# A change to a kernel

A Trainium2 kernel in raw Bass. Each change is traced through the code before it is run; then its result is given, and at the end why.

## The inputs

The reference program's inputs, by name, type and shape:

~~~text
x: float32 [32, 64, 256]
cond_1024: float32 [32, 256]
L0_cond_W: float32 [256, 512]
L0_cond_b: float32 [256]
L0_cond_alpha: float32 [256]
L0_ffn_W_A: float32 [8, 64, 256]
L0_ffn_W_B: float32 [8, 512, 64]
L0_ffn_W_up: float32 [8, 512, 256]
L0_ffn_W_down: float32 [8, 256, 512]
L1_cond_Wx: float32 [256, 256]
L1_cond_Wh: float32 [256, 256]
L1_cond_b: float32 [256]
L1_ffn_w1: float32 [1024, 256]
L1_ffn_w2: float32 [256, 1024]
~~~

## The kernel

This version passes the check below. Parts that the changes do not touch are left out, as marked.

~~~python
import numpy as np
import concourse.bass as bass
from concourse import mybir
from contextlib import ExitStack
F32 = mybir.dt.float32
F16 = mybir.dt.float16
I32 = mybir.dt.int32
ALU = mybir.AluOpType
ACT = mybir.ActivationFunctionType
AXX = mybir.AxisListType.X
P = 128
BATCH, STEPS, D = 32, 64, 256
KT = D // P
E, R, F = 8, 64, 512
FT = F // P
HID = 4 * D
HT = HID // P
NTOK = BATCH * STEPS
TILES = NTOK // P
SPT = P // BATCH
STILES = 2 * NTOK // P + E - 1
BIG = 3.0e38
EPS = 1e-5
ROUND = 1536.0
def live(t, count=TILES):
    return not isinstance(t, int) or 0 <= t < count
def later(n):
    return not isinstance(n, int) or n >= 1
def adaln_ffn(nc, x_fm, x_tm, h0_fm, w0, b0, alpha, wa, wb, wup, wdn, w1c, b1c, w1, w2, out):
    hs_dram = nc.dram_tensor("hs_rows", (NTOK, 2 * D), F16, kind="Internal").ap()
    y_dram = nc.dram_tensor("y_rows", (STILES * P, D), F32, kind="Internal").ap()
    ctx = ExitStack()
    with ctx:
        def sb(name, shape, dt=F32):
            return ctx.enter_context(nc.sbuf_tensor(name, shape, dt))
        def sem(name):
            return ctx.enter_context(nc.semaphore(name))
        ident = sb("ident", [P, P], F16)
        ones = sb("ones", [P, P], F16)
        before = sb("before", [P, P], F16)
# ... lines 41 to 47 left out
        z_hi = sb("z_hi", [P, KT, NTOK], F16)
# ... lines 49 to 56 left out
        stage = [sb(f"stage{i}", [P, 4096]) for i in range(2)]
        rows = stage[1][:, :].rearrange("p (t d) -> p t d", t=TILES)
        wa_s = sb("wa_s", [P, 2, KT, E, P], F16)
        wb_s = sb("wb_s", [P, E, F], F16)
        wup_s = sb("wup_s", [P, 2, KT, E, F], F16)
        wdn_s = sb("wdn_s", [P, 2, FT, E, D], F16)
# ... lines 63 to 85 left out
        both = sb("both", [P, E, TILES], F16)
# ... lines 87 to 99 left out
        slot_hi = sb("slot_hi", [P, 2, TILES])
        slot_lo = sb("slot_lo", [P, 2, TILES])
        le = sb("le", [P, STILES, E])
        tile_exp = sb("tile_exp", [P, STILES])
        tile_exp_i = sb("tile_exp_i", [P, STILES], I32)
        token_of = sb("token_of", [P, STILES], I32)
        root = sb("root", [P, 2, TILES])
        root_q = sb("root_q", [P, 2, TILES])
# ... lines 108 to 110 left out
        xs = [sb(f"xs{i}", [P, 2 * D], F16) for i in range(2)]
        xt = [sb(f"xt{i}", [P, 2, KT, P], F16) for i in range(2)]
        gh_s = sb("gh_s", [P, 2, P], F16)
        silu = sb("silu", [P, FT, P])
        act = sb("act", [P, FT, P])
        act_hi = [sb(f"act_hi{i}", [P, FT, P], F16) for i in range(2)]
        act_lo = [sb(f"act_lo{i}", [P, FT, P], F16) for i in range(2)]
        xa = sb("xa", [P, D])
        x1_s = sb("x1_s", [P, 2, D], F16)
        x1t = sb("x1t", [P, 2, KT, P], F16)
# ... lines 121 to 141 left out
        bank = [ctx.enter_context(nc.psum_tensor(f"bank{i}", [P, 512], F32)) for i in range(8)]
        def fm(b, n=KT):
            return bank[b][:, 0:n * P].rearrange("p (k t) -> p k t", k=n)
        def fm16(b, n):
            return bank[b][:, 0:n * P // 2].bitcast(F16).rearrange("p (k t) -> p k t", k=n)
        s_const = sem("s_const")
        s_in = sem("s_in")
        s_z = [sem(f"s_z{i}") for i in range(4)]
        s_rows = sem("s_rows")
        s_stage = [sem(f"s_stage{i}") for i in range(2)]
        s_free = sem("s_free")
        s_w0 = sem("s_w0")
        s_pool = sem("s_pool")
        s_zs = sem("s_zs")
# ... lines 156 to 185 left out
        xt_ready = sem("xt_ready")
        gh_mm = sem("gh_mm")
        gh_hi_r = sem("gh_hi_r")
        gh_lo_r = sem("gh_lo_r")
        g_mm = sem("g_mm")
        silu_r = sem("silu_r")
        act_r = sem("act_r")
        act_hi_r = sem("act_hi_r")
        act_lo_r = sem("act_lo_r")
        y_mm = sem("y_mm")
        y_out = sem("y_out")
        y_st = [sem(f"y_st{i}") for i in range(2)]
        s_wsum = sem("s_wsum")
# ... lines 199 to 228 left out
        waited = sem("waited")
        block = ctx.enter_context(nc.Block())
        UPE = E * F
        def staged():
            st = lambda c, n: stage[c % 2][:, 0:n]
            lst = []
            lst.append(("wa", [(stage[0][:, 0:KT * E * R].rearrange("p (k n) -> p k n", k=KT),
                                wa.rearrange("(k p) n -> p k n", p=P))]))
            lst.append(("wb", [(stage[1][0:R, :], wb), (stage[1][R:P, :], wb)]))
            for k in range(KT):
                lst.append(("up", [(st(k, UPE), wup[k * P:(k + 1) * P, :])]))
            for k in range(2):
                lst.append(("dn", [(st(k, 4096).rearrange("p (k n) -> p k n", k=2),
                                    wdn[2 * k * P:(2 * k + 2) * P, :].rearrange("(k p) n -> p k n", p=P))]))
            return lst
        @block.sync
        def _(sp):
            sp.dma_start(wrec[:, 0:2], w0.rearrange("m (k p) n -> p m k n", p=P)).then_inc(s_in, 16)
            for c in range(2):
                for r in (0, 32):
                    sp.dma_start(bias_f[r:r + 1, c, :], (b0, b1c)[c].rearrange("(a n) -> a n", a=1)).then_inc(s_in, 16)
            sp.dma_start(h0[:, :, :], h0_fm.rearrange("(k p) b -> p k b", p=P)).then_inc(s_in, 16)
            with nc.allow_non_contiguous_dma(reason="two numbers per partition"):
                sp.dma_start(leak_in[:, :], alpha.rearrange("(k p) -> p k", p=P)).then_inc(s_in, 16)
            zq = NTOK // 4
            for c in range(4):
                sp.dma_start(z[:, :, c * zq:(c + 1) * zq],
                             x_fm[:, c * zq:(c + 1) * zq].rearrange("(k p) t -> p k t", p=P)).then_inc(s_z[c], 16)
                if c == 0:
                    for dst, src in staged()[0][1]:
                        sp.dma_start(dst, src).then_inc(s_stage[0], 16)
                    for dst, src in staged()[1][1]:
                        sp.dma_start(dst, src).then_inc(s_stage[1], 16)
            sp.dma_start(wrec[:, 2:4], w1c.rearrange("m (k p) n -> p m k n", p=P)).then_inc(s_rows, 16)
            for n, (_, loads) in enumerate(staged()):
                if n >= 2:
                    sp.wait_ge(s_free, n - 1)
                    for dst, src in loads:
                        sp.dma_start(dst, src).then_inc(s_stage[n % 2], 16)
            def store_rows(tile, par):
                sp.wait_ge(rows_out, tile + 1)
                sp.dma_start(hs_dram[bass.ds(tile * P, P), :], hs_out[par][:, :]).then_inc(rows_st[par], 16)
            store_rows(0, 0)
            with sp.Fori(0, (TILES - 2) // 2) as i:
                store_rows(2 * i + 1, 1)
                store_rows(2 * i + 2, 0)
            store_rows(TILES - 1, 1)
            sp.wait_ge(s_wts, 1)
            sp.dma_start(stage[0][:, 0:KT * HID].rearrange("p (k n) -> p k n", k=KT),
                         w1.rearrange("(k p) n -> p k n", p=P)).then_inc(s_stage[0], 16)
            sp.dma_start(stage[0][:, KT * HID:2 * KT * HID].rearrange("p (k n) -> p k n", k=HT),
                         w2.rearrange("(k p) n -> p k n", p=P)).then_inc(s_stage[0], 16)
            sp.dma_start(rows, x_tm.rearrange("(t p) d -> p t d", p=P)).then_inc(s_rows, 16)
            def store_y(j, par):
                sp.wait_ge(y_out, j + 1)
                sp.dma_start(y_dram[bass.ds(j * P, P), :], y_sb[par][:, :]).then_inc(y_st[par], 16)
            with sp.Fori(0, STILES // 2) as i:
                store_y(2 * i, 0)
                store_y(2 * i + 1, 1)
            store_y(STILES - 1, 0)
            def store_out(tile, par):
                sp.wait_ge(out_ready, tile + 1)
                sp.dma_start(out[bass.ds(tile * P, P), :], out_sb[par][:, :]).then_inc(out_st[par], 16)
            with sp.Fori(0, TILES // 2) as i:
                store_out(2 * i, 0)
                store_out(2 * i + 1, 1)
            sp.wait_ge(out_st[0], 16 * TILES // 2)
            sp.wait_ge(out_st[1], 16 * TILES // 2)
        @block.gpsimd
        def _(pool):
            own = [0]
            def then_wait(ins):
                own[0] += 1
                ins.then_inc(s_pool, 1)
                pool.wait_ge(s_pool, own[0])
            zq = TILES // 4
            def split_z(tile):
                cols = slice(tile * P, (tile + 1) * P)
                then_wait(pool.tensor_copy(z_hi[:, :, cols], z[:, :, cols]))
                pool.tensor_tensor(z_lo[:, :, cols], z[:, :, cols], z_hi[:, :, cols], ALU.subtract).then_inc(s_zs, 1)
            pool.memset(ident[:, :], 0.0).then_inc(s_pool, 1)
            pool.memset(before[:, :], 1.0).then_inc(s_pool, 1)
            pool.memset(ones[:, :], 1.0)
# ... lines 312 to 319 left out
                    pool.wait_ge(s_z[0], 16)
                split_z(tile)
            def split(hi, lo, src):
                then_wait(pool.tensor_copy(hi, src))
                return pool.tensor_tensor(lo, src, hi, ALU.subtract)
            pool.wait_ge(s_stage[0], 16)
            src = stage[0][:, 0:KT * E * R].rearrange("p (k e r) -> p k e r", k=KT, e=E)
            for k in range(KT):
                then_wait(pool.tensor_copy(wa_s[:, 0, k, :, 0:R], src[:, k]))
                then_wait(pool.tensor_tensor(wa_s[:, 1, k, :, 0:R], src[:, k], wa_s[:, 0, k, :, 0:R], ALU.subtract))
            for k in range(KT):
                for part in range(2):
                    ins = pool.tensor_copy(wa_s[:, part, k, :, R:P], wa_s[:, part, k, :, 0:R])
            ins.then_inc(s_wa, 1)
            pool.wait_ge(s_wa, 1)
            pool.sem_inc(s_free, 1)
            for tile in range(2, TILES):
                if tile % zq == 0:
                    pool.wait_ge(s_z[tile // zq], 16)
                split_z(tile)
            pool.wait_ge(s_stage[1], 32)
            then_wait(pool.tensor_copy(wb_s[:, :, :], stage[1][:, :].rearrange("p (e f) -> p e f", e=E)))
            then_wait(pool.tensor_tensor(wb_s[R:P, :, :], stage[1][R:P, :].rearrange("p (e f) -> p e f", e=E),
                                         wb_s[R:P, :, :], ALU.subtract))
            pool.sem_inc(s_free, 1)
            for k in range(KT):
                pool.wait_ge(s_stage[k], 32 if k == 0 else 48)
                src = stage[k][:, 0:UPE].rearrange("p (e f) -> p e f", e=E)
                then_wait(split(wup_s[:, 0, k], wup_s[:, 1, k], src))
                pool.sem_inc(s_free, 1)
            for k in range(2):
                pool.wait_ge(s_stage[k], 48 if k == 0 else 64)
                src = stage[k][:, :].rearrange("p (k e f) -> p k e f", k=2, e=E)
                for t in range(2):
                    then_wait(split(wdn_s[:, 0, 2 * k + t], wdn_s[:, 1, 2 * k + t], src[:, t]))
            pool.sem_inc(s_wts, 1)
            pool.iota(iota_slot[:, :], pattern=[[1, P]], base=0, channel_multiplier=0,
# ... lines 357 to 411 left out
            def quantise_hidden(t, par):
                pool.wait_ge(qs_ready, t + 1)
                if live(t - 1):
                    pool.wait_ge(hqt_mm, t)
                pool.sem_inc(waited, 1)
                pool.tensor_scalar(hq[:, :], hid[par][:, :], quant2[par][:, :], ROUND, ALU.mult, ALU.add
                                   ).then_inc(hq_ready, 1)
            def tanh_tile(k, par):
                if live(k + 1):
                    split_x1(k + 1)
                if live(k + 2):
                    gather_y(k + 2, par)
                if live(k - 2):
                    quantise_hidden(k - 2, par)
# ... lines 426 to 436 left out
        def _(sc):
            sc.wait_ge(s_h0, 1)
            sc.activation(warm[:, 0:1], leak[:, 0, 0:1], ACT.Sigmoid)
            def square(k, half):
                if half == 0:
                    sc.wait_ge(gate_mm, k)
                    if live(k - 2):
                        sc.wait_ge(score_done, k - 1)
                cols = slice(half * 256, (half + 1) * 256)
                sc.activation(sq[:, cols], bank[2][:, cols], ACT.Square).then_inc(sq_done, 1)
            def gate_tile(k, par):
                for s in range(SPT):
# ... lines 449 to 452 left out
                    sc.wait_ge(v_ready, n + 1)
                    sc.activation(h_hi[par][:, :, cols], v[:, :, :], ACT.Tanh).then_inc(hi_ready, 1)
                    sc.activation(h32[:, :, :], v[:, :, :], ACT.Tanh).then_inc(h_ready, 1)
                    if live(k - 1) and s >= 2:
# ... lines 457 to 467 left out
            sc.activation(mixw[:, 0, :], diff[:, :], ACT.Sigmoid)
            sc.activation(mixw[:, 1, :], diff[:, :], ACT.Sigmoid, scale=-1.0).then_inc(s_mix, 1)
            sc.activation(warm[:, 1:2], leak[:, 0, 0:1], ACT.Silu)
            def y_tile(j, par):
                sc.wait_ge(y_mm, j + 1)
                if live(j - 2, STILES):
                    sc.wait_ge(y_st[par], 8 * (j - par))
                sc.activation(y_sb[par][:, :], bank[6][:, 0:D], ACT.Copy).then_inc(y_out, 1)
            def expert_tile(j, par):
                sc.wait_ge(gh_mm, j + 1)
                if live(j - 1, STILES):
                    sc.wait_ge(g_mm, j)
                sc.activation(gh_s[:, 0, :], bank[1][:, 0:P], ACT.Copy).then_inc(gh_hi_r, 1)
                sc.wait_ge(g_mm, j + 1)
                if live(j - 1, STILES):
                    sc.wait_ge(act_r, j)
                sc.activation(silu[:, :, :], fm(2 + par, FT), ACT.Silu).then_inc(silu_r, 1)
                sc.wait_ge(act_r, j + 1)
                if live(j - 2, STILES):
                    sc.wait_ge(y_mm, j - 1)
                sc.activation(act_hi[par][:, :, :], act[:, :, :], ACT.Copy).then_inc(act_hi_r, 1)
                if live(j - 1, STILES):
                    y_tile(j - 1, 1 - par)
            for j in range(3):
                expert_tile(j, j % 2)
            with sc.Fori(0, (STILES - 3) // 2) as i:
                expert_tile(2 * i + 3, 1)
                expert_tile(2 * i + 4, 0)
            y_tile(STILES - 1, 0)
            sc.activation(warm[:, 2:3], leak[:, 0, 0:1], ACT.Gelu)
            def gelu(t, par, half):
                if half == 0:
                    sc.wait_ge(up_mm, t + 1)
                    sc.wait_ge(gs_ready, t + 1)
                    if live(t - 2):
                        sc.wait_ge(hq_ready, t - 1)
                sc.activation(hid[par][:, half * 512:(half + 1) * 512], bank[4 + half][:, :], ACT.Gelu,
                              scale=deq1[:, bass.ds(t, 1)]).then_inc(gelu_done, 1)
            def copy_hqt(t, half):
                if half == 0:
                    sc.wait_ge(hqt_mm, t + 1)
                    if live(t - 1):
                        sc.wait_ge(down_mm, t)
                sc.activation(hqt[:, half * 4:(half + 1) * 4, :], fm16(7, HT)[:, half * 4:(half + 1) * 4, :],
                              ACT.Copy, bias=-ROUND).then_inc(hqt_ready, 1)
            def tanh_tile(k, par):
                for s in range(SPT):
# ... lines 515 to 534 left out
        def _(pe):
# ... lines 536 to 563 left out
            def z_project(t, par, ft):
                tc = bass.ds(t * P, P)
                if ft == 0:
                    pe.wait_ge(s_zs, t + 1)
                project(t, par, ft, 1, 0, lambda kt: z_hi[:, kt, tc], lambda kt: z_lo[:, kt, tc])
            def rows_of(t, par):
                if live(t - 1):
                    pe.wait_ge(rows_out, t)
                for part, h in enumerate((h_hi[par], h_lo[par])):
                    for kt in range(KT):
                        ins = nc.tensor.transpose(fm16(3, 4)[:, part * KT + kt, :], h[:, kt, :], ident[:, :])
                ins.then_inc(rows_t, 1)
# ... lines 576 to 618 left out
            mm(bank[4][:, 0:P], before[:, :], sel, start=True, stop=True)
            mm(bank[5][:, 0:P], ones[:, :], sel, start=True, stop=True).then_inc(s_rank, 1)
            for c in range(2):
                pe.wait_ge(s_oh, c + 1)
                for t in range(TILES):
                    ins = mm(bank[0][:, 0:STILES], oh[c][:, t, :], id_tile[:, c, t, :],
                             start=c == 0 and t == 0, stop=c == 1 and t == TILES - 1)
            ins.then_inc(s_inv, 1)
            def load_expert(j):
                return pe.value_load(tile_exp_i[0:1, bass.ds(j, 1)], min_val=0, max_val=E - 1)
            def transposed_h(j, par):
                pe.wait_ge(gathered[par], 8 * (j - par) + 16)
                if live(j - 1, STILES):
                    pe.wait_ge(xt_ready, j)
                for c in range(2 * KT):
                    ins = nc.tensor.transpose(fm16(0, 4)[:, c, :], xs[par][:, c * P:(c + 1) * P], ident[:, :])
                ins.then_inc(xt_mm, 1)
            def w_slice(w, part, kt, e, cols):
                return w[:, part, kt, bass.ds(e, 1), cols].rearrange("p a n -> p (a n)")
            def down(j, par):
                e = load_expert(j)
                pe.wait_ge(act_hi_r, j + 1)
                pe.wait_ge(act_lo_r, j + 1)
                if live(j - 1, STILES):
                    pe.wait_ge(y_out, j)
                todo = [(ft, a, b) for ft in range(FT) for a, b in ((0, 0), (0, 1), (1, 0))]
                for n, (ft, a, b) in enumerate(todo):
                    ins = mm(bank[6][:, 0:D], (act_hi, act_lo)[a][par][:, ft, :],
                             w_slice(wdn_s, b, ft, e, slice(0, D)), start=n == 0, stop=n == len(todo) - 1)
                ins.then_inc(y_mm, 1)
            def expert_tile(j, par):
                e = load_expert(j)
                pe.wait_ge(xt_ready, j + 1)
                if live(j - 1, STILES):
                    pe.wait_ge(gh_lo_r, j)
                todo = [(kt, a, b) for kt in range(KT) for a, b in ((0, 0), (0, 1), (1, 0))]
                for n, (kt, a, b) in enumerate(todo):
                    ins = mm(bank[1][:, 0:P], w_slice(wa_s, a, kt, e, slice(0, P)), xt[par][:, b, kt, :],
                             start=n == 0, stop=n == 5)
                ins.then_inc(gh_mm, 1)
                if live(j + 1, STILES):
                    transposed_h(j + 1, 1 - par)
                if live(j - 2, STILES):
                    pe.wait_ge(act_r, j - 1)
                for ft in range(FT):
                    for n, (kt, a, b) in enumerate(todo):
                        mm(fm(4 + par, FT)[:, ft, :], w_slice(wup_s, a, kt, e, slice(ft * P, (ft + 1) * P)),
                           xt[par][:, b, kt, :], start=n == 0, stop=n == 5)
                pe.wait_ge(gh_hi_r, j + 1)
                pe.wait_ge(gh_lo_r, j + 1)
                if live(j - 2, STILES):
                    pe.wait_ge(silu_r, j - 1)
                for ft in range(FT):
                    for part in range(2):
                        ins = mm(fm(2 + par, FT)[:, ft, :],
                                 wb_s[:, bass.ds(e, 1), ft * P:(ft + 1) * P].rearrange("p a n -> p (a n)"),
                                 gh_s[:, part, :], start=part == 0, stop=part == 1)
                ins.then_inc(g_mm, 1)
                if live(j - 1, STILES):
                    down(j - 1, 1 - par)
            pe.wait_ge(s_route, 1)
            pe.wait_ge(s_wts, 1)
            transposed_h(0, 0)
            for j in range(3):
                expert_tile(j, j % 2)
            with pe.Fori(0, (STILES - 5) // 2) as i:
                expert_tile(2 * i + 3, 1)
                expert_tile(2 * i + 4, 0)
            expert_tile(STILES - 2, 1)
            expert_tile(STILES - 1, 0)
            down(STILES - 1, 0)
            pe.wait_ge(s_wsum, 1)
            mm(bank[7][:, 0:2], onesf[:, :], wabs[:, :], start=True, stop=True).then_inc(s_wmean, 1)
            def x1_transposed(t):
                pe.wait_ge(x1_split, t + 1)
                if live(t - 1):
                    pe.wait_ge(x1t_ready, t)
                for c in range(2 * KT):
                    ins = nc.tensor.transpose(fm16(3, 4)[:, c, :],
                                              x1_s[:, c // KT, (c % KT) * P:(c % KT + 1) * P], ident[:, :])
                ins.then_inc(x1t_mm, 1)
            def x1_project(t, par, ft):
                if ft == 0:
                    pe.wait_ge(x1t_ready, t + 1)
                project(t, par, ft, 3, 1, lambda kt: x1t[:, 0, kt, :], lambda kt: x1t[:, 1, kt, :])
# ... lines 704 to 711 left out
            def xq_transposed(t):
                pe.wait_ge(xq_ready, t + 1)
                for kt in range(KT):
                    ins = nc.tensor.transpose(fm16(2, KT)[:, kt, :], xq[:, kt * P:(kt + 1) * P], ident[:, :])
                ins.then_inc(xqt_mm, 1)
# ... lines 717 to 725 left out
            def hq_transposed(t):
                pe.wait_ge(hq_ready, t + 1)
                if live(t - 1):
                    pe.wait_ge(hqt_ready, 2 * t)
                for c in range(HT):
                    ins = nc.tensor.transpose(fm16(7, HT)[:, c, :], hq[:, c * P:(c + 1) * P], ident[:, :])
                ins.then_inc(hqt_mm, 1)
            def down_quantised(t):
                pe.wait_ge(hqt_ready, 2 * t + 2)
                if live(t - 1):
                    pe.wait_ge(out_ready, t)
                for c in range(HT):
                    ins = mm(bank[6][:, 0:D], hqt[:, c, :], w2_q[:, c, :], start=c == 0, stop=c == HT - 1)
                ins.then_inc(down_mm, 1)
# ... lines 740 to 783 left out
        def _(dve):
            ve = nc.vector
            own = [0]
            def link(ins):
                own[0] += 1
                ins.then_inc(s_prep, 1)
                dve.wait_ge(s_prep, own[0])
            def by_token(x):
                return x.rearrange("p e t -> p t e")
            ve.memset(c127[:, :], 127.0)
            ve.memset(bias_s[:, :, :], 0.0)
            link(ve.memset(leak[:, :, :], 1.0))
            dve.wait_ge(s_in, 16 * 7)
            for m in range(2):
                link(ve.tensor_copy(wrec_hi[:, m], wrec[:, m]))
# ... lines 799 to 808 left out
            link(ins)
            ve.tensor_tensor(hl[:, :, :], h0[:, :, :], leak[:, :, :], ALU.mult).then_inc(hl_done, 1)
            dve.wait_ge(hl_done, 1)
            dve.sem_inc(s_h0, 1)
# ... lines 813 to 831 left out
            def copy_rows(t, par):
                dve.wait_ge(rows_t, t + 1)
                if live(t - 2):
                    dve.wait_ge(rows_st[par], 8 * (t - par))
                ve.tensor_copy(hs_out[par][:, :], bank[3][:, 0:D].bitcast(F16)).then_inc(rows_out, 1)
            def sum_squares(t):
                dve.wait_ge(sq_done, 2 * t + 2)
                ve.tensor_reduce(by_token(score[:, :, bass.ds(t, 1)]),
                                 sq[:, :].rearrange("p (a e r) -> p a e r", a=1, e=E), AXX, ALU.add
                                 ).then_inc(score_done, 1)
# ... lines 842 to 904 left out
                dve.wait_ge(s_oh, c + 1)
            link(ve.tensor_tensor(le[:, :, :], tile_end[:, :].unsqueeze(1).broadcast_to([P, STILES, E]),
                                  iota_tile_e[:, :, :], ALU.is_le))
            link(ve.tensor_reduce(tile_exp[:, :], le[:, :, :], AXX, ALU.add))
            link(ve.tensor_scalar(tile_exp_i[:, :], tile_exp[:, :], float(E - 1), None, ALU.min))
            dve.wait_ge(s_inv, 1)
            link(ve.tensor_copy(token_of[:, :], bank[0][:, 0:STILES]))
            dve.sem_inc(s_route, 1)
# ... lines 913 to 920 left out
            def copy_xt(j, par):
                dve.wait_ge(xt_mm, j + 1)
                if live(j - 2, STILES):
                    dve.wait_ge(g_mm, j - 1)
                ve.tensor_copy(xt[par][:, :, :, :].rearrange("p a k t -> p (a k t)"),
                               bank[0][:, 0:D].bitcast(F16)).then_inc(xt_ready, 1)
            def expert_tile(j, par):
                dve.wait_ge(gh_hi_r, j + 1)
                ve.tensor_tensor(gh_s[:, 1, :], bank[1][:, 0:P], gh_s[:, 0, :], ALU.subtract).then_inc(gh_lo_r, 1)
                if live(j + 1, STILES):
                    copy_xt(j + 1, 1 - par)
                dve.wait_ge(silu_r, j + 1)
                if live(j - 1, STILES):
                    dve.wait_ge(act_hi_r, j)
                    dve.wait_ge(act_lo_r, j)
                ve.tensor_tensor(act[:, :, :], silu[:, :, :], fm(4 + par, FT), ALU.mult).then_inc(act_r, 1)
                dve.wait_ge(act_hi_r, j + 1)
                ve.tensor_tensor(act_lo[par][:, :, :], act[:, :, :], act_hi[par][:, :, :],
                                 ALU.subtract).then_inc(act_lo_r, 1)
            copy_xt(0, 0)
            for j in range(3):
                expert_tile(j, j % 2)
            wst = [stage[0][:, c * KT * HID:(c + 1) * KT * HID] for c in range(2)]
            wq = [w1_q[:, :, :].rearrange("p k n -> p (k n)"), w2_q[:, :, :].rearrange("p k n -> p (k n)")]
            with dve.Fori(0, (STILES - 5) // 2) as i:
                expert_tile(2 * i + 3, 1)
                expert_tile(2 * i + 4, 0)
            dve.wait_ge(s_stage[0], 80)
            expert_tile(STILES - 2, 1)
            ve.tensor_reduce(wabs[:, 0:1], wst[0], AXX, ALU.add, apply_absolute_value=True)
            expert_tile(STILES - 1, 0)
            ve.tensor_reduce(wabs[:, 1:2], wst[1], AXX, ALU.add, apply_absolute_value=True).then_inc(s_wsum, 1)
            def combine(t, par):
                dve.wait_ge(c_gath[par], 16 * (t - par) + 32)
                row = rows[:, bass.ds(t, 1), :].rearrange("p a d -> p (a d)")
                ve.scalar_tensor_tensor(xa[:, :], ya[par][:, :], mixw[:, 0, bass.ds(t, 1)], row,
                                        ALU.mult, ALU.add).then_inc(c_xa, 1)
                dve.wait_ge(c_xa, t + 1)
                ve.scalar_tensor_tensor(row, yb[par][:, :], mixw[:, 1, bass.ds(t, 1)], xa[:, :],
                                        ALU.mult, ALU.add).then_inc(x1_ready, 1)
            def copy_x1t(t):
                dve.wait_ge(x1t_mm, t + 1)
                ve.tensor_copy(x1t[:, :, :, :].rearrange("p a k t -> p (a k t)"),
                               bank[3][:, 0:D].bitcast(F16)).then_inc(x1t_ready, 1)
            dve.wait_ge(s_wmean, 1)
            link(ve.tensor_scalar(wscale[:, :], bank[7][:, 0:2], 1.0 / (HID * D), EPS, ALU.mult, ALU.max))
# ... lines 967 to 996 left out
            def quantise_input(t):
                if live(t - 1):
                    dve.wait_ge(xqt_mm, t)
                ve.tensor_scalar(xq[:, :], bank[2][:, 0:D], peak[:, 3:4], ROUND, ALU.mult, ALU.add
                                 ).then_inc(xq_ready, 1)
            def copy_xqt(t):
                dve.wait_ge(xqt_mm, t + 1)
                if live(t - 1):
                    dve.wait_ge(up_mm, t)
                ve.tensor_scalar(xqt[:, :, :], fm16(2, KT), -ROUND, None, ALU.add).then_inc(xqt_ready, 1)
            def peak_hidden(t, par, half):
                dve.wait_ge(gelu_done, 2 * t + half + 1)
                ve.tensor_reduce(peak2[:, half:half + 1], hid[par][:, half * 512:(half + 1) * 512],
                                 AXX, ALU.max, apply_absolute_value=True).then_inc(hid_half, 1)
# ... lines 1011 to 1019 left out
            def write_out(t, par):
                dve.wait_ge(down_mm, t + 1)
                if live(t - 2):
                    dve.wait_ge(out_st[par], 8 * (t - par))
                ve.scalar_tensor_tensor(out_sb[par][:, :], bank[6][:, 0:D], deq2[:, bass.ds(t, 1)],
                                        rows[:, bass.ds(t, 1), :].rearrange("p a d -> p (a d)"),
                                        ALU.mult, ALU.add).then_inc(out_ready, 1)
# ... lines 1027 to 1063 left out
def kernel(x, cond_1024, L0_cond_W, L0_cond_b, L0_cond_alpha, L0_ffn_W_A, L0_ffn_W_B, L0_ffn_W_up,
# ... lines 1065 to 1087 left out
    args = [nc.dram_tensor(k, a.shape, F32, kind="ExternalInput").ap() for k, a in arrays.items()]
    out = nc.dram_tensor("out", (NTOK, D), F32, kind="ExternalOutput").ap()
# ... lines 1090 to 1093 left out
~~~

## The check

Each version is built for the chip and then run in the instruction-level simulator with its race detector on. The run must end, and the outputs must be finite and agree with the reference within bounds. A version can fail by a data race, a semaphore race, a deadlock, NaN or inf, wrong values, a read of memory that it has not written, or a refusal by the build. The simulator fills memory that was never written with NaN and refuses most reads of bytes that still belong to an earlier tile.

## Change 1, to the kernel above

~~~diff
--- before.py
+++ after.py
@@ -100,8 +100,9 @@
         slot_hi = sb("slot_hi", [P, 2, TILES])
         slot_lo = sb("slot_lo", [P, 2, TILES])
         le = sb("le", [P, STILES, E])
-        tile_exp = sb("tile_exp", [P, STILES])
-        tile_exp_i = sb("tile_exp_i", [P, STILES], I32)
+        near = sb("near", [P, STILES + 3])
+        word = sb("word", [P, STILES])
+        word_i = sb("word_i", [P, STILES], I32)
         token_of = sb("token_of", [P, STILES], I32)
         root = sb("root", [P, 2, TILES])
         root_q = sb("root_q", [P, 2, TILES])
@@ -111,10 +112,10 @@
         xs = [sb(f"xs{i}", [P, 2 * D], F16) for i in range(2)]
         xt = [sb(f"xt{i}", [P, 2, KT, P], F16) for i in range(2)]
         gh_s = sb("gh_s", [P, 2, P], F16)
-        silu = sb("silu", [P, FT, P])
-        act = sb("act", [P, FT, P])
-        act_hi = [sb(f"act_hi{i}", [P, FT, P], F16) for i in range(2)]
-        act_lo = [sb(f"act_lo{i}", [P, FT, P], F16) for i in range(2)]
+        silu = sb("silu", [P, F])
+        act = sb("act", [P, F])
+        act_s = sb("act_s", [P, 2, F], F16)
+        act_t = sb("act_t", [P, 2, FT, P], F16)
         xa = sb("xa", [P, D])
         x1_s = sb("x1_s", [P, 2, D], F16)
         x1t = sb("x1t", [P, 2, KT, P], F16)
@@ -149,7 +150,7 @@
         s_z = [sem(f"s_z{i}") for i in range(4)]
         s_rows = sem("s_rows")
         s_stage = [sem(f"s_stage{i}") for i in range(2)]
-        s_free = sem("s_free")
+        s_restage = [sem(f"s_restage{i}") for i in range(2)]
         s_w0 = sem("s_w0")
         s_pool = sem("s_pool")
         s_zs = sem("s_zs")
@@ -188,10 +189,14 @@
         gh_hi_r = sem("gh_hi_r")
         gh_lo_r = sem("gh_lo_r")
         g_mm = sem("g_mm")
+        u_mm = sem("u_mm")
         silu_r = sem("silu_r")
         act_r = sem("act_r")
         act_hi_r = sem("act_hi_r")
         act_lo_r = sem("act_lo_r")
+        at_mm = sem("at_mm")
+        at_hi_r = sem("at_hi_r")
+        at_lo_r = sem("at_lo_r")
         y_mm = sem("y_mm")
         y_out = sem("y_out")
         y_st = [sem(f"y_st{i}") for i in range(2)]
@@ -229,18 +234,11 @@
         waited = sem("waited")
         block = ctx.enter_context(nc.Block())
         UPE = E * F
-        def staged():
-            st = lambda c, n: stage[c % 2][:, 0:n]
-            lst = []
-            lst.append(("wa", [(stage[0][:, 0:KT * E * R].rearrange("p (k n) -> p k n", k=KT),
-                                wa.rearrange("(k p) n -> p k n", p=P))]))
-            lst.append(("wb", [(stage[1][0:R, :], wb), (stage[1][R:P, :], wb)]))
-            for k in range(KT):
-                lst.append(("up", [(st(k, UPE), wup[k * P:(k + 1) * P, :])]))
-            for k in range(2):
-                lst.append(("dn", [(st(k, 4096).rearrange("p (k n) -> p k n", k=2),
-                                    wdn[2 * k * P:(2 * k + 2) * P, :].rearrange("(k p) n -> p k n", p=P))]))
-            return lst
+        staged = [[(stage[0][:, 0:KT * E * R].rearrange("p (k n) -> p k n", k=KT), wa.rearrange("(k p) n -> p k n", p=P))],
+                  [(stage[1][0:R, :], wb), (stage[1][R:P, :], wb)]]
+        staged += [[(stage[k][:, 0:UPE], wup[k * P:(k + 1) * P, :])] for k in range(KT)]
+        staged += [[(stage[k][:, :].rearrange("p (k n) -> p k n", k=2),
+                     wdn[2 * k * P:(2 * k + 2) * P, :].rearrange("(k p) n -> p k n", p=P))] for k in range(2)]
         @block.sync
         def _(sp):
             sp.dma_start(wrec[:, 0:2], w0.rearrange("m (k p) n -> p m k n", p=P)).then_inc(s_in, 16)
@@ -255,16 +253,10 @@
                 sp.dma_start(z[:, :, c * zq:(c + 1) * zq],
                              x_fm[:, c * zq:(c + 1) * zq].rearrange("(k p) t -> p k t", p=P)).then_inc(s_z[c], 16)
                 if c == 0:
-                    for dst, src in staged()[0][1]:
-                        sp.dma_start(dst, src).then_inc(s_stage[0], 16)
-                    for dst, src in staged()[1][1]:
-                        sp.dma_start(dst, src).then_inc(s_stage[1], 16)
+                    for n in range(2):
+                        for dst, src in staged[n]:
+                            sp.dma_start(dst, src).then_inc(s_stage[n], 16)
             sp.dma_start(wrec[:, 2:4], w1c.rearrange("m (k p) n -> p m k n", p=P)).then_inc(s_rows, 16)
-            for n, (_, loads) in enumerate(staged()):
-                if n >= 2:
-                    sp.wait_ge(s_free, n - 1)
-                    for dst, src in loads:
-                        sp.dma_start(dst, src).then_inc(s_stage[n % 2], 16)
             def store_rows(tile, par):
                 sp.wait_ge(rows_out, tile + 1)
                 sp.dma_start(hs_dram[bass.ds(tile * P, P), :], hs_out[par][:, :]).then_inc(rows_st[par], 16)
@@ -302,9 +294,14 @@
                 ins.then_inc(s_pool, 1)
                 pool.wait_ge(s_pool, own[0])
             zq = TILES // 4
+            def high(hi, src):
+                return pool.tensor_scalar(hi, src, 1.0, 0.0, ALU.mult, ALU.add)
+            def load_staged(n):
+                for dst, src in staged[n]:
+                    pool.dma_start(dst, src).then_inc(s_restage[n % 2], 16)
             def split_z(tile):
                 cols = slice(tile * P, (tile + 1) * P)
-                then_wait(pool.tensor_copy(z_hi[:, :, cols], z[:, :, cols]))
+                then_wait(high(z_hi[:, :, cols], z[:, :, cols]))
                 pool.tensor_tensor(z_lo[:, :, cols], z[:, :, cols], z_hi[:, :, cols], ALU.subtract).then_inc(s_zs, 1)
             pool.memset(ident[:, :], 0.0).then_inc(s_pool, 1)
             pool.memset(before[:, :], 1.0).then_inc(s_pool, 1)
@@ -320,35 +317,35 @@
                     pool.wait_ge(s_z[0], 16)
                 split_z(tile)
             def split(hi, lo, src):
-                then_wait(pool.tensor_copy(hi, src))
+                then_wait(high(hi, src))
                 return pool.tensor_tensor(lo, src, hi, ALU.subtract)
             pool.wait_ge(s_stage[0], 16)
             src = stage[0][:, 0:KT * E * R].rearrange("p (k e r) -> p k e r", k=KT, e=E)
             for k in range(KT):
-                then_wait(pool.tensor_copy(wa_s[:, 0, k, :, 0:R], src[:, k]))
+                then_wait(high(wa_s[:, 0, k, :, 0:R], src[:, k]))
                 then_wait(pool.tensor_tensor(wa_s[:, 1, k, :, 0:R], src[:, k], wa_s[:, 0, k, :, 0:R], ALU.subtract))
             for k in range(KT):
                 for part in range(2):
-                    ins = pool.tensor_copy(wa_s[:, part, k, :, R:P], wa_s[:, part, k, :, 0:R])
+                    ins = high(wa_s[:, part, k, :, R:P], wa_s[:, part, k, :, 0:R])
             ins.then_inc(s_wa, 1)
             pool.wait_ge(s_wa, 1)
-            pool.sem_inc(s_free, 1)
+            load_staged(2)
             for tile in range(2, TILES):
                 if tile % zq == 0:
                     pool.wait_ge(s_z[tile // zq], 16)
                 split_z(tile)
             pool.wait_ge(s_stage[1], 32)
-            then_wait(pool.tensor_copy(wb_s[:, :, :], stage[1][:, :].rearrange("p (e f) -> p e f", e=E)))
+            then_wait(high(wb_s[:, :, :], stage[1][:, :].rearrange("p (e f) -> p e f", e=E)))
             then_wait(pool.tensor_tensor(wb_s[R:P, :, :], stage[1][R:P, :].rearrange("p (e f) -> p e f", e=E),
                                          wb_s[R:P, :, :], ALU.subtract))
-            pool.sem_inc(s_free, 1)
+            load_staged(3)
             for k in range(KT):
-                pool.wait_ge(s_stage[k], 32 if k == 0 else 48)
+                pool.wait_ge(s_restage[k], 16)
                 src = stage[k][:, 0:UPE].rearrange("p (e f) -> p e f", e=E)
                 then_wait(split(wup_s[:, 0, k], wup_s[:, 1, k], src))
-                pool.sem_inc(s_free, 1)
+                load_staged(4 + k)
             for k in range(2):
-                pool.wait_ge(s_stage[k], 48 if k == 0 else 64)
+                pool.wait_ge(s_restage[k], 32)
                 src = stage[k][:, :].rearrange("p (k e f) -> p k e f", k=2, e=E)
                 for t in range(2):
                     then_wait(split(wdn_s[:, 0, 2 * k + t], wdn_s[:, 1, 2 * k + t], src[:, t]))
@@ -468,32 +465,46 @@
             sc.activation(mixw[:, 0, :], diff[:, :], ACT.Sigmoid)
             sc.activation(mixw[:, 1, :], diff[:, :], ACT.Sigmoid, scale=-1.0).then_inc(s_mix, 1)
             sc.activation(warm[:, 1:2], leak[:, 0, 0:1], ACT.Silu)
-            def y_tile(j, par):
+            def copy_gh(j):
+                sc.wait_ge(gh_mm, j + 1)
+                if live(j - 1, STILES):
+                    sc.wait_ge(g_mm, j)
+                sc.activation(gh_s[:, 0, :], bank[1][:, 0:P], ACT.Copy).then_inc(gh_hi_r, 1)
+            def store_tile(j, par):
                 sc.wait_ge(y_mm, j + 1)
                 if live(j - 2, STILES):
                     sc.wait_ge(y_st[par], 8 * (j - par))
                 sc.activation(y_sb[par][:, :], bank[6][:, 0:D], ACT.Copy).then_inc(y_out, 1)
+            def copy_act_lo(j):
+                sc.wait_ge(at_mm, j + 1)
+                if live(j - 1, STILES):
+                    sc.wait_ge(y_mm, j)
+                sc.activation(act_t[:, 1, :, :], fm16(7, 2 * FT)[:, FT:, :], ACT.Copy).then_inc(at_lo_r, 1)
             def expert_tile(j, par):
-                sc.wait_ge(gh_mm, j + 1)
+                if live(j, STILES):
+                    sc.wait_ge(g_mm, j + 1)
+                    if live(j - 1, STILES):
+                        sc.wait_ge(act_r, j)
+                    sc.activation(silu[:, :], bank[2 + par][:, :], ACT.Silu).then_inc(silu_r, 1)
                 if live(j - 1, STILES):
-                    sc.wait_ge(g_mm, j)
-                sc.activation(gh_s[:, 0, :], bank[1][:, 0:P], ACT.Copy).then_inc(gh_hi_r, 1)
-                sc.wait_ge(g_mm, j + 1)
+                    copy_act_lo(j - 1)
+                if live(j + 1, STILES):
+                    copy_gh(j + 1)
+                if live(j, STILES):
+                    sc.wait_ge(act_r, j + 1)
+                    if live(j - 1, STILES):
+                        sc.wait_ge(at_mm, j)
+                    sc.activation(act_s[:, 0, :], act[:, :], ACT.Copy).then_inc(act_hi_r, 1)
                 if live(j - 1, STILES):
-                    sc.wait_ge(act_r, j)
-                sc.activation(silu[:, :, :], fm(2 + par, FT), ACT.Silu).then_inc(silu_r, 1)
-                sc.wait_ge(act_r, j + 1)
-                if live(j - 2, STILES):
-                    sc.wait_ge(y_mm, j - 1)
-                sc.activation(act_hi[par][:, :, :], act[:, :, :], ACT.Copy).then_inc(act_hi_r, 1)
-                if live(j - 1, STILES):
-                    y_tile(j - 1, 1 - par)
+                    store_tile(j - 1, 1 - par)
+            copy_gh(0)
             for j in range(3):
                 expert_tile(j, j % 2)
-            with sc.Fori(0, (STILES - 3) // 2) as i:
+            with sc.Fori(0, (STILES - 5) // 2) as i:
                 expert_tile(2 * i + 3, 1)
                 expert_tile(2 * i + 4, 0)
-            y_tile(STILES - 1, 0)
+            for j in range(STILES - 2, STILES + 1):
+                expert_tile(j, j % 2)
             sc.activation(warm[:, 2:3], leak[:, 0, 0:1], ACT.Gelu)
             def gelu(t, par, half):
                 if half == 0:
@@ -624,8 +635,12 @@
                     ins = mm(bank[0][:, 0:STILES], oh[c][:, t, :], id_tile[:, c, t, :],
                              start=c == 0 and t == 0, stop=c == 1 and t == TILES - 1)
             ins.then_inc(s_inv, 1)
-            def load_expert(j):
-                return pe.value_load(tile_exp_i[0:1, bass.ds(j, 1)], min_val=0, max_val=E - 1)
+            def load_experts(j):
+                packed = pe.value_load(word_i[0:1, bass.ds(j, 1)], min_val=0, max_val=E ** 4 - 1)
+                return [pe.snap((packed >> 3 * c) & (E - 1), min_val=0, max_val=E - 1) for c in range(4)]
+            parts = ((0, 0), (0, 1), (1, 0))
+            def w_slice(w, part, kt, e):
+                return w[:, part, kt, bass.ds(e, 1), :].rearrange("p a n -> p (a n)")
             def transposed_h(j, par):
                 pe.wait_ge(gathered[par], 8 * (j - par) + 16)
                 if live(j - 1, STILES):
@@ -633,60 +648,88 @@
                 for c in range(2 * KT):
                     ins = nc.tensor.transpose(fm16(0, 4)[:, c, :], xs[par][:, c * P:(c + 1) * P], ident[:, :])
                 ins.then_inc(xt_mm, 1)
-            def w_slice(w, part, kt, e, cols):
-                return w[:, part, kt, bass.ds(e, 1), cols].rearrange("p a n -> p (a n)")
-            def down(j, par):
-                e = load_expert(j)
-                pe.wait_ge(act_hi_r, j + 1)
-                pe.wait_ge(act_lo_r, j + 1)
-                if live(j - 1, STILES):
-                    pe.wait_ge(y_out, j)
-                todo = [(ft, a, b) for ft in range(FT) for a, b in ((0, 0), (0, 1), (1, 0))]
-                for n, (ft, a, b) in enumerate(todo):
-                    ins = mm(bank[6][:, 0:D], (act_hi, act_lo)[a][par][:, ft, :],
-                             w_slice(wdn_s, b, ft, e, slice(0, D)), start=n == 0, stop=n == len(todo) - 1)
-                ins.then_inc(y_mm, 1)
-            def expert_tile(j, par):
-                e = load_expert(j)
+            def gate_hidden(j, par, e):
                 pe.wait_ge(xt_ready, j + 1)
                 if live(j - 1, STILES):
                     pe.wait_ge(gh_lo_r, j)
-                todo = [(kt, a, b) for kt in range(KT) for a, b in ((0, 0), (0, 1), (1, 0))]
-                for n, (kt, a, b) in enumerate(todo):
-                    ins = mm(bank[1][:, 0:P], w_slice(wa_s, a, kt, e, slice(0, P)), xt[par][:, b, kt, :],
+                for n, (kt, a, b) in enumerate((kt, a, b) for kt in range(KT) for a, b in parts):
+                    ins = mm(bank[1][:, 0:P], w_slice(wa_s, a, kt, e), xt[par][:, b, kt, :],
                              start=n == 0, stop=n == 5)
                 ins.then_inc(gh_mm, 1)
-                if live(j + 1, STILES):
-                    transposed_h(j + 1, 1 - par)
-                if live(j - 2, STILES):
-                    pe.wait_ge(act_r, j - 1)
-                for ft in range(FT):
-                    for n, (kt, a, b) in enumerate(todo):
-                        mm(fm(4 + par, FT)[:, ft, :], w_slice(wup_s, a, kt, e, slice(ft * P, (ft + 1) * P)),
-                           xt[par][:, b, kt, :], start=n == 0, stop=n == 5)
+            def gate_product(j, par, e):
                 pe.wait_ge(gh_hi_r, j + 1)
                 pe.wait_ge(gh_lo_r, j + 1)
                 if live(j - 2, STILES):
                     pe.wait_ge(silu_r, j - 1)
-                for ft in range(FT):
-                    for part in range(2):
-                        ins = mm(fm(2 + par, FT)[:, ft, :],
-                                 wb_s[:, bass.ds(e, 1), ft * P:(ft + 1) * P].rearrange("p a n -> p (a n)"),
-                                 gh_s[:, part, :], start=part == 0, stop=part == 1)
+                for part in range(2):
+                    ins = mm(bank[2 + par][:, :], gh_s[:, part, :],
+                             wb_s[:, bass.ds(e, 1), :].rearrange("p a n -> p (a n)"), start=part == 0, stop=part == 1)
                 ins.then_inc(g_mm, 1)
+            def up(j, par, kt, e):
+                if kt == 0:
+                    pe.wait_ge(xt_ready, j + 1)
+                    if live(j - 2, STILES):
+                        pe.wait_ge(act_r, j - 1)
+                for n, (a, b) in enumerate(parts):
+                    ins = mm(bank[4 + par][:, :], xt[par][:, b, kt, :], w_slice(wup_s, a, kt, e),
+                             start=kt == 0 and n == 0, stop=kt == KT - 1 and n == 2)
+                if kt == KT - 1:
+                    ins.then_inc(u_mm, 1)
+            def transposed_act(j):
+                pe.wait_ge(act_hi_r, j + 1)
+                pe.wait_ge(act_lo_r, j + 1)
                 if live(j - 1, STILES):
-                    down(j - 1, 1 - par)
+                    pe.wait_ge(at_hi_r, j)
+                    pe.wait_ge(at_lo_r, j)
+                for part in range(2):
+                    for ft in range(FT):
+                        ins = nc.tensor.transpose(fm16(7, 2 * FT)[:, part * FT + ft, :],
+                                                  act_s[:, part, ft * P:(ft + 1) * P], ident[:, :])
+                ins.then_inc(at_mm, 1)
+            def down(j, e):
+                pe.wait_ge(at_hi_r, j + 1)
+                pe.wait_ge(at_lo_r, j + 1)
+                if live(j - 1, STILES):
+                    pe.wait_ge(y_out, j)
+                todo = [(ft, a, b) for ft in range(FT) for a, b in parts]
+                for n, (ft, a, b) in enumerate(todo):
+                    ins = mm(bank[6][:, 0:D], act_t[:, a, ft, :], w_slice(wdn_s, b, ft, e),
+                             start=n == 0, stop=n == len(todo) - 1)
+                ins.then_inc(y_mm, 1)
+            def expert_tile(j, par, experts):
+                e_last, e, e_next = experts
+                up(j, par, 0, e)
+                if live(j - 1, STILES):
+                    transposed_act(j - 1)
+                up(j, par, 1, e)
+                if live(j + 1, STILES):
+                    gate_hidden(j + 1, 1 - par, e_next)
+                if live(j + 2, STILES):
+                    transposed_h(j + 2, par)
+                if live(j - 1, STILES):
+                    down(j - 1, e_last)
+                if live(j + 1, STILES):
+                    gate_product(j + 1, 1 - par, e_next)
             pe.wait_ge(s_route, 1)
             pe.wait_ge(s_wts, 1)
             transposed_h(0, 0)
-            for j in range(3):
-                expert_tile(j, j % 2)
+            transposed_h(1, 1)
+            es = load_experts(0)
+            gate_hidden(0, 0, es[1])
+            gate_product(0, 0, es[1])
+            expert_tile(0, 0, es[0:3])
+            es = load_experts(1)
+            expert_tile(1, 1, es[0:3])
+            expert_tile(2, 0, es[1:4])
             with pe.Fori(0, (STILES - 5) // 2) as i:
-                expert_tile(2 * i + 3, 1)
-                expert_tile(2 * i + 4, 0)
-            expert_tile(STILES - 2, 1)
-            expert_tile(STILES - 1, 0)
-            down(STILES - 1, 0)
+                es = load_experts(2 * i + 3)
+                expert_tile(2 * i + 3, 1, es[0:3])
+                expert_tile(2 * i + 4, 0, es[1:4])
+            es = load_experts(STILES - 2)
+            expert_tile(STILES - 2, 1, es[0:3])
+            expert_tile(STILES - 1, 0, es[1:4])
+            transposed_act(STILES - 1)
+            down(STILES - 1, es[2])
             pe.wait_ge(s_wsum, 1)
             mm(bank[7][:, 0:2], onesf[:, :], wabs[:, :], start=True, stop=True).then_inc(s_wmean, 1)
             def x1_transposed(t):
@@ -792,6 +835,7 @@
                 return x.rearrange("p e t -> p t e")
             ve.memset(c127[:, :], 127.0)
             ve.memset(bias_s[:, :, :], 0.0)
+            ve.memset(near[:, :], 0.0)
             link(ve.memset(leak[:, :, :], 1.0))
             dve.wait_ge(s_in, 16 * 7)
             for m in range(2):
@@ -905,8 +949,12 @@
                 dve.wait_ge(s_oh, c + 1)
             link(ve.tensor_tensor(le[:, :, :], tile_end[:, :].unsqueeze(1).broadcast_to([P, STILES, E]),
                                   iota_tile_e[:, :, :], ALU.is_le))
-            link(ve.tensor_reduce(tile_exp[:, :], le[:, :, :], AXX, ALU.add))
-            link(ve.tensor_scalar(tile_exp_i[:, :], tile_exp[:, :], float(E - 1), None, ALU.min))
+            link(ve.tensor_reduce(near[:, 1:STILES + 1], le[:, :, :], AXX, ALU.add))
+            link(ve.tensor_scalar(near[:, 1:STILES + 1], near[:, 1:STILES + 1], float(E - 1), None, ALU.min))
+            link(ve.scalar_tensor_tensor(word[:, :], near[:, 3:], float(E), near[:, 2:STILES + 2], ALU.mult, ALU.add))
+            link(ve.scalar_tensor_tensor(word[:, :], word[:, :], float(E), near[:, 1:STILES + 1], ALU.mult, ALU.add))
+            link(ve.scalar_tensor_tensor(word[:, :], word[:, :], float(E), near[:, 0:STILES], ALU.mult, ALU.add))
+            link(ve.tensor_copy(word_i[:, :], word[:, :]))
             dve.wait_ge(s_inv, 1)
             link(ve.tensor_copy(token_of[:, :], bank[0][:, 0:STILES]))
             dve.sem_inc(s_route, 1)
@@ -921,23 +969,37 @@
             def copy_xt(j, par):
                 dve.wait_ge(xt_mm, j + 1)
                 if live(j - 2, STILES):
-                    dve.wait_ge(g_mm, j - 1)
+                    dve.wait_ge(u_mm, j - 1)
                 ve.tensor_copy(xt[par][:, :, :, :].rearrange("p a k t -> p (a k t)"),
                                bank[0][:, 0:D].bitcast(F16)).then_inc(xt_ready, 1)
-            def expert_tile(j, par):
+            def copy_gh_lo(j):
                 dve.wait_ge(gh_hi_r, j + 1)
                 ve.tensor_tensor(gh_s[:, 1, :], bank[1][:, 0:P], gh_s[:, 0, :], ALU.subtract).then_inc(gh_lo_r, 1)
+            def copy_act_hi(j):
+                dve.wait_ge(at_mm, j + 1)
+                if live(j - 1, STILES):
+                    dve.wait_ge(y_mm, j)
+                ve.tensor_copy(act_t[:, 0, :, :], fm16(7, 2 * FT)[:, 0:FT, :]).then_inc(at_hi_r, 1)
+            def expert_tile(j, par):
+                if live(j - 1, STILES):
+                    copy_act_hi(j - 1)
+                if live(j, STILES):
+                    dve.wait_ge(silu_r, j + 1)
+                    dve.wait_ge(u_mm, j + 1)
+                    if live(j - 1, STILES):
+                        dve.wait_ge(act_hi_r, j)
+                        dve.wait_ge(act_lo_r, j)
+                    ve.tensor_tensor(act[:, :], silu[:, :], bank[4 + par][:, :], ALU.mult).then_inc(act_r, 1)
                 if live(j + 1, STILES):
-                    copy_xt(j + 1, 1 - par)
-                dve.wait_ge(silu_r, j + 1)
-                if live(j - 1, STILES):
-                    dve.wait_ge(act_hi_r, j)
-                    dve.wait_ge(act_lo_r, j)
-                ve.tensor_tensor(act[:, :, :], silu[:, :, :], fm(4 + par, FT), ALU.mult).then_inc(act_r, 1)
-                dve.wait_ge(act_hi_r, j + 1)
-                ve.tensor_tensor(act_lo[par][:, :, :], act[:, :, :], act_hi[par][:, :, :],
-                                 ALU.subtract).then_inc(act_lo_r, 1)
+                    copy_gh_lo(j + 1)
+                if live(j, STILES):
+                    dve.wait_ge(act_hi_r, j + 1)
+                    ve.tensor_tensor(act_s[:, 1, :], act[:, :], act_s[:, 0, :], ALU.subtract).then_inc(act_lo_r, 1)
+                if live(j + 2, STILES):
+                    copy_xt(j + 2, par)
             copy_xt(0, 0)
+            copy_xt(1, 1)
+            copy_gh_lo(0)
             for j in range(3):
                 expert_tile(j, j % 2)
             wst = [stage[0][:, c * KT * HID:(c + 1) * KT * HID] for c in range(2)]
@@ -945,10 +1007,11 @@
             with dve.Fori(0, (STILES - 5) // 2) as i:
                 expert_tile(2 * i + 3, 1)
                 expert_tile(2 * i + 4, 0)
-            dve.wait_ge(s_stage[0], 80)
+            dve.wait_ge(s_stage[0], 48)
             expert_tile(STILES - 2, 1)
             ve.tensor_reduce(wabs[:, 0:1], wst[0], AXX, ALU.add, apply_absolute_value=True)
             expert_tile(STILES - 1, 0)
+            expert_tile(STILES, 1)
             ve.tensor_reduce(wabs[:, 1:2], wst[1], AXX, ALU.add, apply_absolute_value=True).then_inc(s_wsum, 1)
             def combine(t, par):
                 dve.wait_ge(c_gath[par], 16 * (t - par) + 32)
~~~

### Trace

1. Hunks in order.
 - `near`, `word`, `word_i` replace `tile_exp`, `tile_exp_i`.
 - `silu` and `act` become [P, F]. `act_s` and `act_t` replace `act_hi`/`act_lo`.
 - `s_restage[2]` replaces `s_free`; `u_mm`, `at_mm`, `at_hi_r`, `at_lo_r` are new.
 - `staged` becomes a list. SP issues entries 0 and 1, Pool issues 2 to 5.
 - `high` replaces Pool's `tensor_copy`.
 - ScalarE: `copy_gh`, `store_tile`, `copy_act_lo`, new order, tail to j = STILES.
 - PE: packed expert loads, tokens on the partitions of banks 2 to 5, transposes into bank 7.
 - VectorE: `near` memset, packing, `copy_act_hi`, `copy_gh_lo`, `u_mm` waits, `s_stage[0]` at 48.

2. Sizes. STILES = 4096/128 + 7 = 39. Four 1024 B activation buffers go; `act_s` and `act_t` take 2048 B each, an equal sum. `near` is 42*4 = 168 B; `word` and `word_i` match the two removed tensors. Growth is 168 B per partition, small.

3. Does a Pool load overwrite a stage still being read? `load_staged(2)` follows `wait_ge(s_wa, 1)`, and both readers of `stage[0]` went through `then_wait`. `load_staged(3)` follows the waited `wb_s` subtract. `load_staged(4 + k)` follows `then_wait(split(...))`. Each `s_restage[k]` goes 16 (entry 2 or 3), then 32 (entry 4 or 5), and the second load is issued after the wait for 16, so two loads never fill one count together. The full count means the data landed, as the Trainium skill's DMA page states. Closed.

4. SP's later loads: `wait_ge(s_wts, 1)` comes after every split was waited, so w1, w2 and `rows` find both stages free. `s_stage[0]` totals 16 + 16 + 16 = 48, equal to the new wait. `s_stage[1]` totals 32 for the two wb loads. Both counts agree.

5. `high` computes src*1.0 + 0.0 in fp32 and rounds to F16 at the write, with all operands in SBUF; only the sign of zero may change. Operands keep their shapes.

6. Packing. `near[i+1]` holds the expert of tile i, capped at 7. Three fused steps give word[j] = near[j] + 8 near[j+1] + 64 near[j+2] + 512 near[j+3]. `near[:, 3:]` has 39 columns, as have the other slices. The maximum is 4095, exact in fp32. Who writes near[0], near[40], near[41]? The memset, followed by a linked memset on the same FIFO queue; many linked waits lie between. Each packing step is itself linked, and `word_i` is linked before `sem_inc(s_route, 1)`, on which PE waits.

7. Decoding. `packed >> 3 * c` parses as a shift by 3c, so field c names tile j-1+c. Tile 0 uses es[0:3] = (pad, 0, 1). `load_experts(1)` gives (0,1,2) for tile 1 and (1,2,3) for tile 2. Middle trip i = 8: load at 19, tiles 19 and 20 get (18,19,20) and (19,20,21). End: load at 37 gives 36, 37, 38, pad; tile 38 uses 37 and 38; `down(38, es[2])` uses 38. All match.

8. Operands. `gate_product`: lhsT `gh_s[:, part, :]` is 128 x 128, rhs `wb_s` 128 x 512, output one full 2 KiB bank. Rows R:P of `gh_s` repeat the hidden values through wa's duplicated columns while `wb_s[R:P]` holds the low part, so hi and lo weights are both summed. `up`: three products for each of two kt, start once and stop once; between them only bank 7 is written, so bank 4+par's written bits stay. `down` contracts over F with `act_t[:, a, ft, :]`, which the transposes of `act_s` give. `fm16(7, 8)` spans 512 fp32 words, exactly the bank.

9. First trips. PE: transposed_h(0), then transposed_h(1) waits `xt_ready` 1 from copy_xt(0). gate_hidden(0) gives gh_mm 1; copy_gh(0) needs that and copy_gh_lo(0) needs gh_hi_r 1 from copy_gh(0), with copy_xt(1) needing xt_mm 2, already issued. g_mm 1. Tile 0: u_mm 1, gh_mm 2, xt_mm 3, then gate_product(1) waits gh_hi_r 2 and gh_lo_r 2. ScalarE does silu(0), copy_gh(1) on g_mm 1. VectorE does act(0) on silu_r 1 and u_mm 1, then copy_gh_lo(1). g_mm 2 follows.

10. Tile 1: transposed_act(0) needs act_hi_r 1 and act_lo_r 1, both given by round 0. Then u_mm 2, gate_hidden(2) on xt_ready 3 from copy_xt(2) (xt_mm 3, u_mm 1), transposed_h(3), down(0) on at_hi_r 1 and at_lo_r 1. ScalarE's silu(1) needs g_mm 2, act_r 1, then copy_act_lo(0) needs at_mm 1. VectorE's copy_act_hi(0) needs at_mm 1. gate_product(2) needs copy_gh_lo(2), behind act(1) on u_mm 2 and silu_r 2. No cycle. Tile 20 is the same with the counts shifted.

11. Tail: PE and VectorE loop 17 trips over 3 to 36, as does ScalarE now. Tile 38 skips gate_hidden and gate_product; ScalarE's and VectorE's call with j = 39 does the `act_t` copies of tile 38, on at_mm 39, and ScalarE's then `store_tile` of tile 38, on y_mm 39. Parity: `store_tile(38, 1 - 1)` uses buffer 0. SP's `store_y(STILES - 1, 0)` agrees.

12. Reuse. xt[par]: copy_xt(j) waits u_mm j-1, after up(j-2), and gate_hidden(j-2) is earlier in PE's in-order stream. gh_s[0]: g_mm j. gh_s[1]: behind gh_hi_r j+1, itself behind g_mm j. act_s[0]: at_mm j, which implies act_lo_r j. act_s[1]: behind act_hi_r j+1. act_t: both writers wait y_mm j. Banks 2+par: silu_r j-1; 4+par: act_r j-1; 1: gh_lo_r j; 6: y_out j; 7: at_hi_r j and at_lo_r j. Each reuse is ordered.

13. Is bank 7 shared by two engines at once? `copy_act_hi` (VectorE, columns 0:FT) and `copy_act_lo` (ScalarE, columns FT:) both start on `at_mm` j+1 with nothing between them. The Trainium skill's PSUM page says two different engines on one bank and quadrant together raise `PSUM_COLLISION` on silicon, reads against reads included. On the chip this is a real hazard. For the check, both are reads of disjoint bytes into disjoint halves of `act_t`; no write of bank 7 is unordered with either. Whether the race detector reports two reads is not settled by any printed line. This stays open as the chief risk.

14. Later bank 7 use: the `wabs` matmul follows down(38), which waited both copies, so that write is ordered. gather_h is left out; its xs reuse waits cannot be checked. Transposes still count xt_mm once per tile in tile order.

15. Weighing. Counts, decoding, orientation and reuse all close. The riskiest new access is the ScalarE read of bank 7 beside VectorE's; against data hazards it is closed by `pe.wait_ge(at_hi_r, j)` and `pe.wait_ge(at_lo_r, j)`, though a detector that counts reads of a shared bank would report a bank conflict. The forecast is a pass, with that conflict as the likeliest failure.

Verdict before the run: it passes the check (chance of passing: 69 in 100).

### Result

The version failed with a data race.

~~~text
PsumBankConflict: PSUM bank conflict (core 0): Activation READ(bank7) and the earlier DVE READ(bank7) both use PSUM bank 7, partitions 0-31, and nothing orders them: the earlier instruction is DVE instruction #366 and engine Activation is only synchronized with DVE instructions through #364.
Prior Instruction I-4619 : DVE TensorCopy wait:S[at_mm]>=1 out=[dt.float16@act_t_set:[[1024, 128], [1, 512]]] in=[dt.float16@bank7_set:[[1024, 128], [1, 512]]]  update:S[at_hi_r]++1
Current Instruction I-763 : ACT Activation wait:S[at_mm]>=1 out=[dt.float16@act_t_set+512:[[1024, 128], [1, 512]]] in=[dt.float16@bank7_set+512:[[1024, 128], [1, 512]], 0, 1, 0] func=ActivationFunctionType.Copy  update:S[at_lo_r]++1
~~~

## Trying a fix

Step 13 names this fault: DVE #366 is `copy_act_hi(0)`, the Activation I-763 is `copy_act_lo(0)`, both released by `at_mm` >= 1 on bank 7. ACT must also wait for `at_hi_r` j + 1; VectorE's copy comes first in its round, needing no later ScalarE work.

~~~diff
--- before.py
+++ after.py
@@ -478,4 +478,5 @@
             def copy_act_lo(j):
                 sc.wait_ge(at_mm, j + 1)
+                sc.wait_ge(at_hi_r, j + 1)
                 if live(j - 1, STILES):
                     sc.wait_ge(y_mm, j)
~~~

ScalarE now reads bank 7 only after VectorE's read has completed, and the next transposes still wait for both copies. The new wait closes no cycle: `copy_act_hi(j)` needs `at_mm` j + 1 and `y_mm` j, and its DVE predecessors need only earlier ScalarE work. The next `at_hi_r` increment follows `at_lo_r` j + 1, hence the wait. Banks 0 to 6 show no similar pair. Left-out gathers remain the main risk. Chance of passing: 88 in 100.

The patched version passed the check.

The run confirms the added wait under this check; the patched version was not run on a chip. The patch cures the fault: VectorE's read completes before ScalarE's starts. It gives up the overlap of the two bank 7 copies and keeps the rest of the change. "Banks 0 to 6 show no similar pair" can be read only for the printed lines. Those show no other place to mend.

## Why change 1 failed

The rule that decides the case stands on the Trainium skill's PSUM page and in the simulator's report: accesses by two engines to one bank and quadrant need an order, even when both are reads of disjoint columns.

Before the change the experts' activation halves went from SBUF to SBUF and never met in a bank. On bank 1, which both engines did read, `gh_hi_r` put VectorE after ScalarE. The fault would be real on a chip too if the reads overlap: the page reports mostly wrong data for colliding readers.

The trace in hindsight. Step 13 had the pair and the rule, then discounted them: "For the check, both are reads of disjoint bytes". The check is not limited to bytes. With no edge between the two printed copies, the conflict was visible beforehand.

Step 15 then called the access closed against data hazards by `pe.wait_ge(at_hi_r, j)` and `pe.wait_ge(at_lo_r, j)`. Those waits keep PE from rewriting bank 7 and order neither reader against the other. Step 12's "Each reuse is ordered" holds for rewrites only. The patched version puts the missing edge at the reader. The counts in steps 2, 3, 4 and 11 recount correctly.

To carry over. When a change lets two engines access one PSUM bank in the same 32-partition quadrant, look for an order between the two accesses, also when both are reads; disjoint columns, a semaphore that releases both and the writer's later waits do not supply it.
